# First hand-scheduled version of the fused attention, layer-norm and top-2 mixture-of-experts kernel, with grouped token dispatch and manual semaphores on five engines

A Trainium2 kernel in raw Bass, reviewed for correctness before it was run.

## The reference

~~~python
import numpy as np
import jax
import jax.numpy as jnp
def _softmax(x, axis=-1):
    return jax.nn.softmax(x, axis=axis)
def _gelu(x):
    return jax.nn.gelu(x, approximate=True)
def _silu(x):
    return jax.nn.silu(x)
def _sigmoid(x):
    return jax.nn.sigmoid(x)
def _layernorm(x, axis=-1, eps=1e-05):
    m = jnp.mean(x, axis=axis, keepdims=True)
    v = jnp.var(x, axis=axis, keepdims=True)
    return (x - m) / jnp.sqrt(v + eps)
def _scatter_add(tgt, idx, src, axis=0):
    return tgt.at[idx].add(src)
def _segment_sum(src, seg, n):
    return jax.ops.segment_sum(src, seg, n)
kernel_name = 'mk_seq_postln_d1_jaxref_r8_83b021'
def setup_inputs(seed: int=0):
    np.random.seed(seed)
    _w = jnp.asarray
    def _L0_attn_setup():
        import jax, jax.numpy as jnp
        import numpy as np
        B, S, D = (4, 256, 128)
        def _xavier(key, shape):
            bound = float(np.sqrt(6.0 / (shape[0] + shape[1])))
            return jax.random.uniform(key, shape, dtype=jnp.float32, minval=-bound, maxval=bound)
        key = jax.random.key(seed)
        k0, k1, k2, k3 = jax.random.split(key, 4)
        return {'embeddings': jax.random.normal(k0, (B, S, D), dtype=jnp.float32), 'W_Q': _xavier(k1, (D, D)), 'W_K': _xavier(k2, (D, D)), 'W_V': _xavier(k3, (D, D))}
    _L0_attn_in = _L0_attn_setup()
    def _L0_ffn_setup():
        import jax, jax.numpy as jnp
        import numpy as np
        TOP_K = 2
        TEMP = 0.9
        EPS = 1e-05
        B, S, D, F, E = (2, 256, 128, 512, 8)
        def _moe_forward(x, gate_w, gate_b, w1, b1, w2, b2, ln_g, ln_b):
            logits = (x @ gate_w + gate_b) / TEMP
            topk_vals, topk_idx = jax.lax.top_k(logits, TOP_K)
            keep = jax.nn.one_hot(topk_idx, E, dtype=jnp.bool_).any(-2)
            masked = jnp.where(keep, logits, -jnp.inf)
            gate_probs = jax.nn.softmax(masked, axis=-1)
            h = jnp.einsum('bsd,edf->bsef', x, w1) + b1
            h = jax.nn.gelu(h, approximate=False)
            expert_out = jnp.einsum('bsef,efd->bsed', h, w2) + b2
            out = jnp.einsum('bse,bsed->bsd', gate_probs, expert_out)
            mu = out.mean(-1, keepdims=True)
            var = out.var(-1, keepdims=True)
            out = (out - mu) / jnp.sqrt(var + EPS) * ln_g + ln_b
            return out
        key = jax.random.key(seed)
        ks = jax.random.split(key, 4)
        scale_in = 1.0 / np.sqrt(D)
        scale_ff = 1.0 / np.sqrt(F)
        return {'x': jax.random.normal(ks[0], (B, S, D), jnp.float32), 'gate_w': jax.random.normal(ks[1], (D, E), jnp.float32) * scale_in, 'gate_b': jnp.zeros((E,), jnp.float32), 'w1': jax.random.normal(ks[2], (E, D, F), jnp.float32) * scale_in, 'b1': jnp.zeros((E, F), jnp.float32), 'w2': jax.random.normal(ks[3], (E, F, D), jnp.float32) * scale_ff, 'b2': jnp.zeros((E, D), jnp.float32), 'ln_g': jnp.ones((D,), jnp.float32), 'ln_b': jnp.zeros((D,), jnp.float32)}
    _L0_ffn_in = _L0_ffn_setup()
    _d = {'L0_attn_embeddings': _L0_attn_in['embeddings'], 'L0_attn_W_Q': _L0_attn_in['W_Q'], 'L0_attn_W_K': _L0_attn_in['W_K'], 'L0_attn_W_V': _L0_attn_in['W_V'], 'L0_ffn_gate_w': _L0_ffn_in['gate_w'], 'L0_ffn_gate_b': _L0_ffn_in['gate_b'], 'L0_ffn_w1': _L0_ffn_in['w1'], 'L0_ffn_b1': _L0_ffn_in['b1'], 'L0_ffn_w2': _L0_ffn_in['w2'], 'L0_ffn_b2': _L0_ffn_in['b2'], 'L0_ffn_ln_g': _L0_ffn_in['ln_g'], 'L0_ffn_ln_b': _L0_ffn_in['ln_b']}
    _x0 = _d['L0_attn_embeddings']
    _d['L0_attn_embeddings'] = jax.random.normal(jax.random.fold_in(jax.random.key(seed), 1), (8, 512, 128), dtype=_x0.dtype)
    del _x0
    return _d
def reference(L0_attn_embeddings, L0_attn_W_Q, L0_attn_W_K, L0_attn_W_V, L0_ffn_gate_w, L0_ffn_gate_b, L0_ffn_w1, L0_ffn_b1, L0_ffn_w2, L0_ffn_b2, L0_ffn_ln_g, L0_ffn_ln_b):
    def _L0_attn_ref(embeddings, W_Q, W_K, W_V):
        import jax, jax.numpy as jnp
        import numpy as np
        B, S, D = (4, 256, 128)
        def _xavier(key, shape):
            bound = float(np.sqrt(6.0 / (shape[0] + shape[1])))
            return jax.random.uniform(key, shape, dtype=jnp.float32, minval=-bound, maxval=bound)
        _, seq_len, d = embeddings.shape
        Q = embeddings @ W_Q
        K = embeddings @ W_K
        V = embeddings @ W_V
        scale = 1.0 / jnp.sqrt(jnp.float32(d))
        scores = jnp.einsum('bqd,bkd->bqk', Q, K) * scale
        causal = jnp.tril(jnp.ones((seq_len, seq_len), dtype=bool))
        scores = jnp.where(causal[None, :, :], scores, -jnp.inf)
        probs = jax.nn.softmax(scores, axis=-1)
        return jnp.einsum('bqk,bkd->bqd', probs, V)
    def _L0_ffn_ref(x, gate_w, gate_b, w1, b1, w2, b2, ln_g, ln_b):
        import jax, jax.numpy as jnp
        import numpy as np
        TOP_K = 2
        TEMP = 0.9
        EPS = 1e-05
        B, S, D, F, E = (2, 256, 128, 512, 8)
        def _moe_forward(x, gate_w, gate_b, w1, b1, w2, b2, ln_g, ln_b):
            logits = (x @ gate_w + gate_b) / TEMP
            topk_vals, topk_idx = jax.lax.top_k(logits, TOP_K)
            keep = jax.nn.one_hot(topk_idx, E, dtype=jnp.bool_).any(-2)
            masked = jnp.where(keep, logits, -jnp.inf)
            gate_probs = jax.nn.softmax(masked, axis=-1)
            h = jnp.einsum('bsd,edf->bsef', x, w1) + b1
            h = jax.nn.gelu(h, approximate=False)
            expert_out = jnp.einsum('bsef,efd->bsed', h, w2) + b2
            out = jnp.einsum('bse,bsed->bsd', gate_probs, expert_out)
            mu = out.mean(-1, keepdims=True)
            var = out.var(-1, keepdims=True)
            out = (out - mu) / jnp.sqrt(var + EPS) * ln_g + ln_b
            return out
        return _moe_forward(x, gate_w, gate_b, w1, b1, w2, b2, ln_g, ln_b)
    x = L0_attn_embeddings
    x = _layernorm(x + _L0_attn_ref(x, L0_attn_W_Q, L0_attn_W_K, L0_attn_W_V), axis=-1)
    x = _layernorm(x + _L0_ffn_ref(x, L0_ffn_gate_w, L0_ffn_gate_b, L0_ffn_w1, L0_ffn_b1, L0_ffn_w2, L0_ffn_b2, L0_ffn_ln_g, L0_ffn_ln_b), axis=-1)
    return x
_drawn_inputs = setup_inputs
def setup_inputs(seed=0):
    import zlib
    import numpy as np
    out = dict(_drawn_inputs(seed))
    spreads = {'L0_ffn_gate_b': (0.0, 0.1),
     'L0_ffn_b1': (0.0, 0.1),
     'L0_ffn_b2': (0.0, 0.1),
     'L0_ffn_ln_g': (1.0, 0.2),
     'L0_ffn_ln_b': (0.0, 0.1)}
    factors = {}
    for name, (base, spread) in spreads.items():
        noise = np.random.default_rng([zlib.crc32(name.encode()), seed]).standard_normal(out[name].shape)
        drawn = base * np.exp(spread * noise) if base else spread * noise
        out[name] = jnp.asarray(drawn.astype(out[name].dtype))
    for name, factor in factors.items():
        out[name] = (out[name] * factor).astype(out[name].dtype)
    return out
~~~

## The kernel

A first version; none has passed the check yet.

The kernel computes causal attention and the first layer norm one batch at a time, pipelined across the engines. It then routes each token to its two best experts by scattering rows into expert-sorted slot tiles in DRAM. Routing runs in two groups of 3 and 5 batches, so the first group's dispatch overlaps the remaining attention. Expert matmuls use fp16 high and low halves with weights scaled by 64. Results are scattered back, summed in pairs and normalised twice, with one counting semaphore for each hand-over.

~~~python
from contextlib import ExitStack
import concourse.bass as bass
from concourse import mybir
F32 = mybir.dt.float32
F16 = mybir.dt.float16
BF16 = mybir.dt.bfloat16
I32 = mybir.dt.int32
U32 = mybir.dt.uint32
ALU = mybir.AluOpType
ACT = mybir.ActivationFunctionType
AX = mybir.AxisListType
P = 128
GROUPS = (3, 5)
UNROLL = 4
LAG = 2
TEMPERATURE = 0.9
EPS = 1e-5
WSCALE = 64.0
MASKED = -1e30
RSQRT_MAGIC = float(0x5F3759DF)
NEWTON = 3
def moe_block(nc, emb, W_Q, W_K, W_V, gate_w, gate_b, w1, b1, w2, b2, ln_g, ln_b, out):
    B, S, D = emb.shape
    E, _, F = w1.shape
    TB = S // P
    NT = B * TB
    N = NT * P
    FC = F // P
    TOPK = 2
    SCALE = float(D) ** -0.5
    assert D == P and TB == 4 and sum(GROUPS) == B and E == 8
    group_tiles, group_first, group_b0 = [], [], []
    for g, nb in enumerate(GROUPS):
        need = nb * TB * TOPK + E - 1
        group_first.append(sum(group_tiles))
        group_b0.append(sum(GROUPS[:g]))
        group_tiles.append((need + UNROLL - 1) // UNROLL * UNROLL)
    J = sum(group_tiles)
    PREFILL = J // B
    assert J % B == 0
    ROW = D + 2
    GATE, BACK = D, D + 1
    slots = nc.dram_tensor("slots", [J * P, ROW], F32, kind="Internal").ap()
    returned = nc.dram_tensor("returned", [TOPK * N + J * P, D], F32, kind="Internal").ap()
    ctx = ExitStack()
    with ctx:
        def sb(name, shape, dt=F32):
            return ctx.enter_context(nc.sbuf_tensor(name, shape, dt))
        def sem(name):
            return ctx.enter_context(nc.semaphore(name))
        ident = sb("ident", [P, P])
        ident_h = sb("ident_h", [P, P], F16)
        ident_b = sb("ident_b", [P, P], BF16)
        mask = sb("mask", [P, P], BF16)
        before = sb("before", [P, P], F16)
        ones_h = sb("ones_h", [P, P], F16)
        ones = sb("ones", [P, 64])
        expert_id = sb("expert_id", [P, E])
        tile_start = sb("tile_start", [1, max(group_tiles)])
        wq, wk, wv = (sb(n, [P, D]) for n in ("wq", "wk", "wv"))
        wqkT = sb("wqkT", [P, 2 * D])
        mqk = sb("mqk", [P, D])
        x_in = sb("x_in", [P, TB, D])
        x_res = sb("x_res", [P, TB, D])
        xT = sb("xT", [P, S])
        gT = sb("gT", [P, S])
        v = sb("v", [P, TB, D])
        OFF = [P * i * (i + 1) // 2 for i in range(TB + 1)]
        probs = sb("probs", [P, OFF[TB]])
        probsT = sb("probsT", [P, OFF[TB]])
        rowmax = sb("rowmax", [P, NT])
        negmax = sb("negmax", [P, NT])
        rowsum = sb("rowsum", [P, NT])
        rinv = sb("rinv", [P, TB])
        z = sb("z", [P, TB, D])
        stats = sb("stats", [P, TB, 6])
        moments = sb("moments", [P, TB, 2])
        rstd = sb("rstd", [P, TB])
        var, square = sb("var", [P, TB]), sb("square", [P, TB])
        xn = sb("xn", [P, TB, D])
        xnT = sb("xnT", [P, S])
        x_halves = sb("x_halves", [P, TB, 2 * D], F16)
        x1b = sb("x1b", [P, NT, D])
        gw = sb("gw", [P, E])
        gb = sb("gb", [P, E])
        lng = sb("lng", [P, D])
        lnb = sb("lnb", [P, D])
        logits = sb("logits", [P, TB, E])
        top = sb("top", [P, TB, E])
        topi = sb("topi", [P, TB, E], U32)
        topf = sb("topf", [P, TB, TOPK])
        gap = sb("gap", [P, NT])
        egap = sb("egap", [P, NT])
        p1 = sb("p1", [P, NT])
        chosen = sb("chosen", [P, TOPK, NT, E], F16)
        NG = max(GROUPS) * TB * TOPK
        total = sb("total", [P, NG, E])
        running = sb("running", [P, NG, E])
        place = sb("place", [P, NG, E])
        padded_i = sb("padded_i", [P, E], I32)
        padded = sb("padded", [P, E])
        ends = sb("ends", [P, E])
        base = sb("base", [P, E])
        slot_f = sb("slot_f", [P, NG])
        slot_of = sb("slot_of", [P, len(GROUPS), NG], U32)
        passed = sb("passed", [1, max(group_tiles), E])
        passed_n = sb("passed_n", [1, max(group_tiles)])
        expert_of = sb("expert_of", [1, LAG + J + 2], I32)
        rows = sb("rows", [P, TOPK, NT, ROW])
        w1f = sb("w1f", [P, F])
        w2f = sb("w2f", [P, F])
        w1h, w1l = sb("w1h", [P, E * F], F16), sb("w1l", [P, E * F], F16)
        w2h, w2l = sb("w2h", [P, E * F], F16), sb("w2l", [P, E * F], F16)
        BW = F + D
        HI, LO = 0, 32
        bias = sb("bias", [P, E * BW], F16)
        bias_f = sb("bias_f", [LO + 1, BW])
        bias_t = sb("bias_t", [LO + 1, BW], F16)
        slot_x = sb("slot_x", [P, UNROLL, D])
        slot_meta = sb("slot_meta", [P, J, 2])
        slot_xT = sb("slot_xT", [P, 2, 2 * P], F16)
        h = sb("h", [P, 2, F])
        hh, hl = sb("hh", [P, UNROLL, F], F16), sb("hl", [P, UNROLL, F], F16)
        y = sb("y", [P, J, ROW])
        ya, yb = x_in, x_res
        stats2 = sb("stats2", [P, TB, 6])
        moments2 = sb("moments2", [P, TB, 2])
        rstd2 = sb("rstd2", [P, TB])
        res = probs[:, 0:2 * S].rearrange("p (i t d) -> p i t d", i=2, t=TB)
        bank = [ctx.enter_context(nc.psum_tensor(f"bank{i}", [P, 512], F32)) for i in range(8)]
        A0, A1, S01, S2, S3, T0, T1, O = bank
        score = [S01[:, 0:P], S01[:, P:3 * P], S2[:, 0:3 * P], S3[:, 0:4 * P]]
        route = T1
        psT, psH, psY = (A0, A1), (S2, S3), (T0, T1)
        const_ready = sem("const_ready")
        ones_ready = sem("ones_ready")
        w_loaded = sem("w_loaded")
        small_loaded = sem("small_loaded")
        x_in_loaded = sem("x_in_loaded")
        x_res_loaded = sem("x_res_loaded")
        ew_loaded = sem("ew_loaded")
        prefilled = sem("prefilled")
        wT_psum, wT_ready = sem("wT_psum"), sem("wT_ready")
        m_psum, m_ready = sem("m_psum"), sem("m_ready")
        xT_psum, xT_ready = sem("xT_psum"), sem("xT_ready")
        g_psum, g_ready = sem("g_psum"), sem("g_ready")
        v_psum, v_ready = sem("v_psum"), sem("v_ready")
        scores_psum, negmax_ready = sem("scores_psum"), sem("negmax_ready")
        rowmax_ready = sem("rowmax_ready")
        probs_ready = sem("probs_ready")
        pT_psum, pT_act, pT_dve = sem("pT_psum"), sem("pT_act"), sem("pT_dve")
        attn_psum, attn_read = sem("attn_psum"), sem("attn_read")
        dve_step = sem("dve_step")
        xn_ready, xnT_psum, xnT_ready = sem("xn_ready"), sem("xnT_psum"), sem("xnT_ready")
        halves_ready, rows_copied = sem("halves_ready"), sem("rows_copied")
        x1b_ready = sem("x1b_ready")
        logits_psum, logits_read = sem("logits_psum"), sem("logits_read")
        chosen_ready = sem("chosen_ready")
        route_psum, route_read = sem("route_psum"), sem("route_read")
        egap_ready, gap_ready = sem("egap_ready"), sem("gap_ready")
        dispatch_ready = sem("dispatch_ready")
        dispatched = [sem(f"dispatched{g}") for g in range(len(GROUPS))]
        ws_ready = sem("ws_ready")
        wh_ready, wl_ready = sem("wh_ready"), sem("wl_ready")
        slot_loaded = [sem(f"slot_loaded{s}") for s in range(UNROLL)]
        meta_loaded = sem("meta_loaded")
        slotT_psum, slotT_ready = sem("slotT_psum"), sem("slotT_ready")
        h_psum, gelu_ready, h_split = sem("h_psum"), sem("gelu_ready"), sem("h_split")
        hh_ready = sem("hh_ready")
        y_psum, y_ready = sem("y_psum"), sem("y_ready")
        y_returned = [sem(f"y_returned{g}") for g in range(len(GROUPS))]
        pair_loaded, pair_used = sem("pair_loaded"), sem("pair_used")
        res_ready, stored = sem("res_ready"), [sem(f"stored{i}") for i in range(2)]
        NCONST = 12
        UNITS = 3
        UNIT = [(0, 1), (2,), (3,)]
        block = ctx.enter_context(nc.Block())
        emb_t = emb.rearrange("b (t p) d -> b p t d", p=P)
        out_t = out.rearrange("b (t p) d -> b p t d", p=P)
        def at(x, b, n):
            return bass.ds(b * n, n)
        @block.sync
        def _(sp):
            def batch_loads(b, first=False):
                if not first:
                    sp.wait_ge(xT_psum, b)
                sp.dma_start(x_in[:], emb_t[b] if first else
                             emb_t[bass.ds(b, 1)].rearrange("a p t d -> (a p) t d")).then_inc(x_in_loaded, 16)
                if first:
                    sp.dma_start(wq[:], W_Q).then_inc(w_loaded, 16)
                    sp.dma_start(wk[:], W_K).then_inc(w_loaded, 16)
                    sp.dma_start(wv[:], W_V).then_inc(w_loaded, 16)
                    sp.dma_start(gw[:], gate_w).then_inc(small_loaded, 16)
                    sp.dma_start(gb[:], gate_b.rearrange("(a e) -> a e", a=1).broadcast_to([P, E])).then_inc(small_loaded, 16)
                    sp.dma_start(lng[:], ln_g.rearrange("(a e) -> a e", a=1).broadcast_to([P, D])).then_inc(small_loaded, 16)
                    sp.dma_start(lnb[:], ln_b.rearrange("(a e) -> a e", a=1).broadcast_to([P, D])).then_inc(small_loaded, 16)
                if not first:
                    sp.wait_ge(attn_read, b)
                sp.dma_start(x_res[:], emb_t[b] if first else
                             emb_t[bass.ds(b, 1)].rearrange("a p t d -> (a p) t d")).then_inc(x_res_loaded, 16)
                if not first:
                    sp.wait_ge(wl_ready, 3 * b)
                sp.dma_start(w1f[:], w1[bass.ds(b, 1)].rearrange("a p f -> (a p) f")).then_inc(ew_loaded, 16)
                sp.dma_start(w2f[:].rearrange("p (c d) -> p c d", c=FC),
                             w2[bass.ds(b, 1)].rearrange("a (c p) d -> p (a c) d", p=P)).then_inc(ew_loaded, 16)
                for r in (HI, LO):
                    sp.dma_start(bias_f[r:r + 1, 0:F], b1[bass.ds(b, 1)]).then_inc(ew_loaded, 16)
                    sp.dma_start(bias_f[r:r + 1, F:BW], b2[bass.ds(b, 1)]).then_inc(ew_loaded, 16)
                if first:
                    sp.wait_ge(const_ready, NCONST)
                sp.dma_start(slots[bass.ds(b * (PREFILL * P), PREFILL * P), :].rearrange("(j p) w -> p j w", p=P),
                             y[:, bass.ds(b * PREFILL, PREFILL), :]).then_inc(prefilled, 16)
            batch_loads(0, first=True)
            with sp.Fori(1, B) as b:
                batch_loads(b)
            for g in range(len(GROUPS)):
                sp.wait_ge(dispatched[g], 16 * TOPK * GROUPS[g] * TB)
                i0, i1 = group_first[g] // UNROLL, (group_first[g] + group_tiles[g]) // UNROLL
                def slot_loads(i, first=False):
                    if not first:
                        sp.wait_ge(meta_loaded, 16 * i)
                    sp.dma_start(slot_meta[:, bass.ds(i * UNROLL, UNROLL), :],
                                 slots[bass.ds(i * (UNROLL * P), UNROLL * P), GATE:ROW]
                                 .rearrange("(j p) w -> p j w", p=P)).then_inc(meta_loaded, 16)
                    for s in range(UNROLL):
                        if not first:
                            sp.wait_ge(slotT_psum, i * UNROLL + (s - UNROLL + 1))
                        sp.dma_start(slot_x[:, s, :], slots[bass.ds(i * (UNROLL * P) + s * P, P), 0:D]).then_inc(slot_loaded[s], 16)
                if i0 == 0:
                    slot_loads(0, first=True)
                    i0 = 1
                with sp.Fori(i0, i1) as i:
                    slot_loads(i)
            for g in range(len(GROUPS)):
                sp.wait_ge(y_returned[g], 16 * group_tiles[g])
                for b in range(group_b0[g], group_b0[g] + GROUPS[g]):
                    if b:
                        sp.wait_ge(pair_used, b)
                    for k, buf in ((0, ya), (1, yb)):
                        r0 = k * N + b * S
                        sp.dma_start(buf[:], returned[r0:r0 + S, :].rearrange("(t p) d -> p t d", p=P)).then_inc(pair_loaded, 16)
            for i in range(2):
                sp.wait_ge(stored[i], 16 * (B // 2))
        @block.tensor
        def _(pe):
            def transpose_x(b):
                pe.wait_ge(x_in_loaded, (b + 1) * 16)
                if not isinstance(b, int) or b:
                    pe.wait_ge(v_ready, b)
                for t in range(TB):
                    m = nc.tensor.transpose(A0[:, t * P:(t + 1) * P], x_in[:, t, :], ident[:])
                m.then_inc(xT_psum, 1)
            def project_g(b):
                pe.wait_ge(xT_ready, b + 1)
                nc.tensor.matmul(A0[:], mqk[:], xT[:], start=True, stop=True).then_inc(g_psum, 1)
            def project_v(b):
                pe.wait_ge(g_ready, b + 1)
                for t in range(TB):
                    m = nc.tensor.matmul(A0[:, t * P:(t + 1) * P], xT[:, t * P:(t + 1) * P], wv[:], start=True, stop=True)
                m.then_inc(v_psum, 1)
            def scores(b):
                pe.wait_ge(g_ready, b + 1)
                if not isinstance(b, int) or b:
                    pe.wait_ge(probs_ready, b * UNITS)
                for u in range(UNITS):
                    for i in UNIT[u]:
                        nc.tensor.matmul(score[i], gT[:, i * P:(i + 1) * P], xT[:, 0:(i + 1) * P], start=True, stop=False)
                        m = nc.tensor.matmul(score[i][:, i * P:(i + 1) * P], ident_b[:], mask[:], start=False, stop=True)
                    m.then_inc(scores_psum, 1)
            def transpose_probs(b, u):
                bk = (T0, T1, T0)[u]
                pe.wait_ge(probs_ready, b * UNITS + (u + 1))
                if u == 2:
                    pe.wait_ge(pT_act, b * 2 + 1)
                elif u == 0:
                    if not isinstance(b, int) or b:
                        pe.wait_ge(pT_act, b * 2)
                elif not isinstance(b, int) or b:
                    pe.wait_ge(pT_dve, b)
                o0 = OFF[UNIT[u][0]]
                for i in UNIT[u]:
                    for j in range(i + 1):
                        o = OFF[i] + j * P
                        m = nc.tensor.transpose(bk[:, o - o0:o - o0 + P], probs[:, o:o + P], ident[:])
                m.then_inc(pT_psum, 1)
            def weigh_values(b, u):
                if u == 1:
                    pe.wait_ge(pT_dve, b + 1)
                else:
                    pe.wait_ge(pT_act, b * 2 + (1 if u == 0 else 2))
                if u == 0:
                    pe.wait_ge(v_ready, b + 1)
                    if not isinstance(b, int) or b:
                        pe.wait_ge(attn_read, b)
                for i in UNIT[u]:
                    for j in range(i + 1):
                        o = OFF[i] + j * P
                        m = nc.tensor.matmul(O[:, i * P:(i + 1) * P], probsT[:, o:o + P], v[:, j, :],
                                             start=(j == 0), stop=(j == i))
                if u == UNITS - 1:
                    m.then_inc(attn_psum, 1)
            def transpose_xn(b):
                pe.wait_ge(xn_ready, b + 1)
                if not isinstance(b, int) or b:
                    pe.wait_ge(logits_read, b)
                for t in range(TB):
                    m = nc.tensor.transpose(A1[:, t * P:(t + 1) * P], xn[:, t, :], ident[:])
                m.then_inc(xnT_psum, 1)
            def gate(b):
                pe.wait_ge(xnT_ready, b + 1)
                for t in range(TB):
                    m = nc.tensor.matmul(A1[:, t * E:(t + 1) * E], xnT[:, t * P:(t + 1) * P], gw[:], start=True, stop=True)
                m.then_inc(logits_psum, 1)
            def step(b, first=False, last=False):
                if not last:
                    transpose_x(b + 1)
                if not first:
                    transpose_xn(b - 1)
                if not last:
                    project_g(b + 1)
                if not first:
                    gate(b - 1)
                transpose_probs(b, 0)
                transpose_probs(b, 1)
                weigh_values(b, 0)
                transpose_probs(b, 2)
                weigh_values(b, 1)
                weigh_values(b, 2)
                if not last:
                    project_v(b + 1)
                    scores(b + 1)
            def prefix_sums(g):
                last_b = group_b0[g] + GROUPS[g]
                pe.wait_ge(chosen_ready, last_b)
                pe.wait_ge(pT_dve, min(last_b + 2, B))
                t0, n = group_b0[g] * TB, GROUPS[g] * TB
                picked = chosen[:, :, t0:t0 + n, :].rearrange("p k t e -> p k (t e)")
                w = TOPK * n * E
                halves = (T1, O)
                if g:
                    pe.wait_ge(attn_read, last_b)
                else:
                    pe.wait_ge(attn_read, last_b + 2)
                nc.tensor.matmul(halves[0][:, 0:w].rearrange("p (k c) -> p k c", k=TOPK), before[:], picked, start=True, stop=True)
                nc.tensor.matmul(halves[1][:, 0:w].rearrange("p (k c) -> p k c", k=TOPK), ones_h[:], picked, start=True, stop=True).then_inc(route_psum, 1)
            pe.wait_ge(const_ready, NCONST)
            pe.wait_ge(w_loaded, 48)
            nc.tensor.transpose(A1[:, 0:P], wq[:], ident[:])
            nc.tensor.transpose(A1[:, P:2 * P], wk[:], ident[:]).then_inc(wT_psum, 1)
            transpose_x(0)
            pe.wait_ge(wT_ready, 1)
            nc.tensor.matmul(A1[:, 2 * P:3 * P], wqkT[:, 0:P], wqkT[:, P:2 * P], start=True, stop=True).then_inc(m_psum, 1)
            pe.wait_ge(m_ready, 1)
            pe.wait_ge(small_loaded, 64)
            project_g(0)
            project_v(0)
            scores(0)
            ROUTE_AT = group_b0[1] + 2
            step(0, first=True)
            with pe.Fori(1, ROUTE_AT) as b:
                step(b)
            prefix_sums(0)
            with pe.Fori(ROUTE_AT, B - 1) as b:
                step(b)
            step(B - 1, last=True)
            transpose_xn(B - 1)
            gate(B - 1)
            prefix_sums(1)
            pe.wait_ge(wl_ready, 3 * B)
            pe.wait_ge(wh_ready, 4 * B)
            pe.wait_ge(route_read, 2)
            pe.wait_ge(logits_read, B)
            def transpose_slots(i, s):
                j = i * UNROLL + s
                pe.wait_ge(slot_loaded[s], (i + 1) * 16)
                if not isinstance(j, int) or j >= 2:
                    pe.wait_ge(slotT_ready, j - 1)
                src = slot_x[:, s, :].bitcast(F16)
                dst = psT[s % 2][:, 0:P].bitcast(F16)
                for k in range(2):
                    m = nc.tensor.transpose(dst[:, k * P:(k + 1) * P], src[:, k * D:(k + 1) * D], ident_h[:])
                m.then_inc(slotT_psum, 1)
            def expand(i, s, e):
                j = i * UNROLL + s
                pe.wait_ge(slotT_ready, j + 1)
                if not isinstance(j, int) or j >= 2:
                    pe.wait_ge(gelu_ready, j - 1)
                xh, xl = slot_xT[:, s % 2, 0:P], slot_xT[:, s % 2, P:2 * P]
                for c in range(FC):
                    o = psH[s % 2][:, c * P:(c + 1) * P]
                    at_c = bass.ds(e * F + c * P, P)
                    nc.tensor.matmul(o, w1h[:, at_c], xh, start=True, stop=False)
                    nc.tensor.matmul(o, w1h[:, at_c], xl, start=False, stop=False)
                    nc.tensor.matmul(o, w1l[:, at_c], xh, start=False, stop=False)
                    m = nc.tensor.matmul(o, bias[:, bass.ds(e * BW + c * P, P)], ones_h[:], start=False, stop=True)
                m.then_inc(h_psum, 1)
            def contract(j, s, e):
                pe.wait_ge(h_split, j + 1)
                if not isinstance(j, int) or j >= 2:
                    pe.wait_ge(y_ready, j - 1)
                o = psY[s % 2][:, 0:D]
                for c in range(FC):
                    at_c = bass.ds(e * F + c * D, D)
                    a, b_ = hh[:, s, c * P:(c + 1) * P], hl[:, s, c * P:(c + 1) * P]
                    nc.tensor.matmul(o, a, w2h[:, at_c], start=(c == 0), stop=False)
                    nc.tensor.matmul(o, a, w2l[:, at_c], start=False, stop=False)
                    nc.tensor.matmul(o, b_, w2h[:, at_c], start=False, stop=False)
                nc.tensor.matmul(o, ones_h[:], bias[:, bass.ds(e * BW + F, D)], start=False, stop=True).then_inc(y_psum, 1)
            def expert_numbers(i):
                return [pe.value_load(expert_of[0:1, bass.ds(i * UNROLL + k, 1)], min_val=0, max_val=E - 1)
                        for k in range(UNROLL + LAG)]
            def body(i):
                e = expert_numbers(i)
                for s in range(UNROLL):
                    transpose_slots(i, s)
                    if not isinstance(i, int) or s >= LAG:
                        contract(i * UNROLL + s - LAG, (s - LAG) % UNROLL, e[s])
                    expand(i, s, e[s + LAG])
            body(0)
            with pe.Fori(1, J // UNROLL) as i:
                body(i)
            e = expert_numbers(J // UNROLL - 0) if False else None
            for s in range(LAG):
                j = J - LAG + s
                contract(j, j % UNROLL, pe.value_load(expert_of[0:1, j + LAG:j + LAG + 1], min_val=0, max_val=E - 1))
        @block.scalar
        def _(act):
            def copy_g(b):
                act.wait_ge(g_psum, b + 1)
                nc.scalar.activation(gT[:], A0[:], ACT.Copy).then_inc(g_ready, 1)
            def copy_v(b):
                act.wait_ge(v_psum, b + 1)
                nc.scalar.activation(v[:].rearrange("p t d -> p (t d)"), A0[:], ACT.Copy).then_inc(v_ready, 1)
            def copy_xnT(b):
                act.wait_ge(xnT_psum, b + 1)
                nc.scalar.activation(xnT[:], A1[:], ACT.Copy).then_inc(xnT_ready, 1)
            def copy_probsT(b, u):
                act.wait_ge(pT_psum, b * UNITS + (u + 1))
                a, n = OFF[UNIT[u][0]], OFF[UNIT[u][-1] + 1] - OFF[UNIT[u][0]]
                nc.scalar.activation(probsT[:, a:a + n], T0[:, 0:n], ACT.Copy).then_inc(pT_act, 1)
            def exponentials(b):
                for u in range(UNITS):
                    act.wait_ge(negmax_ready, b * UNITS + (u + 1))
                    for i in UNIT[u]:
                        col = bass.ds(b * TB + i, 1)
                        m = nc.scalar.activation(probs[:, OFF[i]:OFF[i + 1]], score[i], ACT.Exp,
                                                 bias=negmax[:, col], scale=SCALE, accum_out=rowsum[:, col])
                    m.then_inc(probs_ready, 1)
            def weights_high(b):
                act.wait_ge(ew_loaded, b * 96 + 96)
                for w in (w1f[:], w2f[:], bias_f[LO:LO + 1, :]):
                    m = nc.scalar.activation(w, w, ACT.Copy, scale=WSCALE)
                m.then_inc(ws_ready, 1)
                act.wait_ge(ws_ready, b + 1)
                if not isinstance(b, int) or b:
                    act.wait_ge(wl_ready, b * 3)
                for high, w in ((w1h[:, bass.ds(b * F, F)], w1f[:]), (w2h[:, bass.ds(b * F, F)], w2f[:]),
                                (bias_t[LO:LO + 1, :], bias_f[LO:LO + 1, :])):
                    nc.scalar.activation(high, w, ACT.Copy).then_inc(wh_ready, 1)
                nc.scalar.activation(bias[HI:HI + 1, bass.ds(b * BW, BW)], bias_f[HI:HI + 1, :], ACT.Copy,
                                     scale=WSCALE).then_inc(wh_ready, 1)
            def step(b, first=False, last=False):
                if not first:
                    copy_xnT(b - 1)
                if not last:
                    copy_g(b + 1)
                copy_probsT(b, 0)
                copy_probsT(b, 2)
                if not last:
                    copy_v(b + 1)
                    exponentials(b + 1)
                weights_high(b)
            def gate_exp(g):
                t0, n = group_b0[g] * TB, GROUPS[g] * TB
                act.wait_ge(gap_ready, g + 1)
                nc.scalar.activation(egap[:, t0:t0 + n], gap[:, t0:t0 + n], ACT.Exp,
                                     scale=1.0 / TEMPERATURE).then_inc(egap_ready, 1)
            act.wait_ge(const_ready, NCONST)
            act.wait_ge(wT_psum, 1)
            nc.scalar.activation(wqkT[:], A1[:, 0:2 * P], ACT.Copy).then_inc(wT_ready, 1)
            act.wait_ge(m_psum, 1)
            nc.scalar.activation(mqk[:], A1[:, 2 * P:3 * P], ACT.Copy).then_inc(m_ready, 1)
            copy_g(0)
            copy_v(0)
            exponentials(0)
            step(0, first=True)
            ROUTE_AT = group_b0[1] + 2
            with act.Fori(1, ROUTE_AT) as b:
                step(b)
            gate_exp(0)
            with act.Fori(ROUTE_AT, B - 1) as b:
                step(b)
            step(B - 1, last=True)
            copy_xnT(B - 1)
            gate_exp(1)
            def body(i):
                for s in range(UNROLL):
                    j = i * UNROLL + s
                    act.wait_ge(slotT_psum, j + 1)
                    if not isinstance(j, int) or j >= 2:
                        act.wait_ge(h_psum, j - 1)
                    nc.scalar.activation(slot_xT[:, s % 2, :], psT[s % 2][:, 0:P].bitcast(F16), ACT.Copy).then_inc(slotT_ready, 1)
                    act.wait_ge(h_psum, j + 1)
                    if not isinstance(j, int) or j >= 2:
                        act.wait_ge(h_split, j - 1)
                    nc.scalar.activation(h[:, s % 2, :], psH[s % 2][:], ACT.Gelu, scale=1.0 / WSCALE).then_inc(gelu_ready, 1)
            body(0)
            with act.Fori(1, J // UNROLL) as i:
                body(i)
            for b in range(B):
                act.wait_ge(res_ready, b + 1)
                act.dma_start(out_t[b], res[:, b % 2]).then_inc(stored[b % 2], 16)
        @block.vector
        def _(dve):
            chain = [0]
            def link(ins):
                chain[0] += 1
                ins.then_inc(dve_step, 1)
                dve.wait_ge(dve_step, chain[0])
            def copy_xT(b):
                dve.wait_ge(xT_psum, b + 1)
                nc.vector.tensor_copy(xT[:], A0[:]).then_inc(xT_ready, 1)
            def maxima(b):
                for u in range(UNITS):
                    dve.wait_ge(scores_psum, b * UNITS + (u + 1))
                    for i in UNIT[u]:
                        m = nc.vector.reduce_max(rowmax[:, bass.ds(b * TB + i, 1)], score[i], AX.X)
                    m.then_inc(rowmax_ready, 1)
                    dve.wait_ge(rowmax_ready, b * UNITS + (u + 1))
                    cols = bass.ds(b * TB + UNIT[u][0], len(UNIT[u]))
                    nc.vector.tensor_scalar(negmax[:, cols], rowmax[:, cols], -SCALE, None, ALU.mult).then_inc(negmax_ready, 1)
            def copy_probsT(b):
                dve.wait_ge(pT_psum, b * UNITS + 2)
                a, n = OFF[2], OFF[3] - OFF[2]
                nc.vector.tensor_copy(probsT[:, a:a + n], T1[:, 0:n]).then_inc(pT_dve, 1)
            def settle(ins=None):
                dve.drain()
            def residual(b):
                lk = settle
                dve.wait_ge(attn_psum, b + 1)
                lk(nc.vector.reciprocal(rinv[:], rowsum[:, bass.ds(b * TB, TB)]))
                dve.wait_ge(x_res_loaded, (b + 1) * 16)
                for t in range(TB):
                    m = nc.vector.scalar_tensor_tensor(out=z[:, t, :], in0=O[:, t * P:(t + 1) * P], scalar=rinv[:, t:t + 1],
                                                       in1=x_res[:, t, :],
                                                       op0=ALU.mult, op1=ALU.add)
                m.then_inc(attn_read, 1)
            def norm_stats(lk, src, st, mo, rs):
                for t in range(TB):
                    m = nc.vector.bn_stats(st[:, t, :], src[:, t, :])
                lk(m)
                for t in range(TB):
                    m = nc.vector.bn_aggr(mo[:, t, :], st[:, t, :])
                lk(m)
                v3 = var[:].rearrange("p (t a) -> p t a", a=1)
                lk(nc.vector.tensor_scalar(v3, mo[:, :, 1:2], EPS, None, ALU.add))
                lk(nc.vector.tensor_scalar(rs[:].bitcast(I32), var[:].bitcast(I32), -0.5, RSQRT_MAGIC, ALU.mult, ALU.add))
                for _ in range(NEWTON):
                    lk(nc.vector.tensor_tensor(square[:], rs[:], rs[:], ALU.mult))
                    lk(nc.vector.scalar_tensor_tensor(out=square[:], in0=square[:], scalar=-0.5, in1=var[:], op0=ALU.mult, op1=ALU.mult))
                    lk(nc.vector.scalar_tensor_tensor(out=rs[:], in0=square[:], scalar=1.5, in1=rs[:], op0=ALU.add, op1=ALU.mult))
            def norm(b):
                lk = settle
                dve.wait_ge(attn_read, b + 1)
                norm_stats(lk, z, stats, moments, rstd)
                if not isinstance(b, int) or b:
                    dve.wait_ge(xnT_psum, b)
                    dve.wait_ge(x1b_ready, b)
                for t in range(TB):
                    m = nc.vector.tensor_scalar(xn[:, t, :], z[:, t, :], moments[:, t, 0:1], rstd[:, t:t + 1],
                                                ALU.subtract, ALU.mult)
                m.then_inc(xn_ready, 1)
                dve.wait_ge(xn_ready, b + 1)
                if not isinstance(b, int) or b:
                    dve.wait_ge(rows_copied, b * 2)
                xh, xl = x_halves[:, :, 0:D], x_halves[:, :, D:2 * D]
                nc.vector.tensor_copy(xh, xn[:]).then_inc(halves_ready, 1)
                dve.wait_ge(halves_ready, b * 2 + 1)
                nc.vector.tensor_tensor(xl, xn[:], xh, ALU.subtract).then_inc(halves_ready, 1)
            def choose(b):
                lk = settle
                dve.wait_ge(logits_psum, b + 1)
                nc.vector.tensor_tensor(logits[:], A1[:, 0:TB * E].rearrange("p (t e) -> p t e", t=TB),
                                        gb[:].rearrange("p (a e) -> p a e", a=1).broadcast_to([P, TB, E]), ALU.add).then_inc(logits_read, 1)
                dve.wait_ge(logits_read, b + 1)
                for t in range(TB):
                    m = nc.vector.max(top[:, t, :], logits[:, t, :])
                lk(m)
                for t in range(TB):
                    m = nc.vector.max_index(topi[:, t, :], top[:, t, :], logits[:, t, :])
                lk(m)
                lk(nc.vector.tensor_copy(topf[:], topi[:, :, 0:TOPK]))
                lk(nc.vector.tensor_tensor(gap[:, bass.ds(b * TB, TB)].rearrange("p (t a) -> p t a", a=1),
                                           top[:, :, 1:2], top[:, :, 0:1], ALU.subtract))
                for k in range(TOPK):
                    m = nc.vector.tensor_tensor(
                        chosen[:, k, bass.ds(b * TB, TB), :],
                        expert_id[:].rearrange("p (a e) -> p a e", a=1).broadcast_to([P, TB, E]),
                        topf[:, :, k:k + 1].broadcast_to([P, TB, E]), ALU.is_equal)
                    if k == 0:
                        lk(m)
                m.then_inc(chosen_ready, 1)
            def step(b, first=False, last=False):
                if not last:
                    copy_xT(b + 1)
                copy_probsT(b)
                residual(b)
                if not last:
                    maxima(b + 1)
                norm(b)
                if not first:
                    choose(b - 1)
            def assign(g):
                t0, n = group_b0[g] * TB, GROUPS[g] * TB
                m, w = TOPK * n, TOPK * n * E
                nc.vector.tensor_scalar(gap[:, t0:t0 + n], gap[:, t0:t0 + n], 1.0, None, ALU.mult).then_inc(gap_ready, 1)
                dve.wait_ge(route_psum, g + 1)
                pre, tot = T1[:, 0:w], O[:, 0:w]
                flat = lambda x: x[:, 0:m, :].rearrange("p m e -> p (m e)")
                link(nc.vector.tensor_copy(flat(total), tot))
                for e in range(E):
                    ins = nc.vector.tensor_tensor_scan(running[:, 0:m, e], ones[:, 0:m], total[:, 0:m, e], 0.0,
                                                       ALU.mult, ALU.add)
                link(ins)
                link(nc.vector.tensor_scalar(padded_i[:], running[:, m - 1, :], float(P - 1), None, ALU.add))
                link(nc.vector.tensor_scalar(padded_i[:], padded_i[:], -P, None, ALU.bitwise_and))
                link(nc.vector.tensor_copy(padded[:], padded_i[:]))
                link(nc.vector.tensor_tensor_scan(ends[:], ones[:, 0:E], padded[:], 0.0, ALU.mult, ALU.add))
                link(nc.vector.tensor_tensor(base[:], ends[:], padded[:], ALU.subtract))
                link(nc.vector.tensor_tensor(flat(place), pre, flat(running), ALU.add))
                link(nc.vector.tensor_tensor(flat(place), flat(place), flat(total), ALU.subtract))
                link(nc.vector.tensor_tensor(place[:, 0:m, :], place[:, 0:m, :],
                                             base[:].rearrange("p (a e) -> p a e", a=1).broadcast_to([P, m, E]), ALU.add))
                for k in range(TOPK):
                    ins = nc.vector.tensor_tensor(place[:, k * n:(k + 1) * n, :], place[:, k * n:(k + 1) * n, :],
                                                  chosen[:, k, t0:t0 + n, :], ALU.mult)
                link(ins)
                link(nc.vector.tensor_reduce(slot_f[:, 0:m], place[:, 0:m, :], AX.X, ALU.add))
                link(nc.vector.tensor_scalar(slot_of[:, g, 0:m], slot_f[:, 0:m], float(group_first[g] * P), None, ALU.add))
                nt = group_tiles[g]
                link(nc.vector.tensor_tensor(passed[:, 0:nt, :],
                                             tile_start[:, 0:nt].rearrange("p (t a) -> p t a", a=1).broadcast_to([1, nt, E]),
                                             ends[0:1, :].rearrange("p (a e) -> p a e", a=1).broadcast_to([1, nt, E]), ALU.is_ge))
                link(nc.vector.tensor_reduce(passed_n[:, 0:nt], passed[:, 0:nt, :], AX.X, ALU.add))
                j0 = LAG + group_first[g]
                link(nc.vector.tensor_scalar(expert_of[:, j0:j0 + nt], passed_n[:, 0:nt], float(E - 1), None, ALU.min))
                dve.wait_ge(egap_ready, g + 1)
                link(nc.vector.tensor_scalar(p1[:, t0:t0 + n], egap[:, t0:t0 + n], WSCALE, WSCALE, ALU.mult, ALU.add))
                link(nc.vector.reciprocal(p1[:, t0:t0 + n], p1[:, t0:t0 + n]))
                col = lambda k: rows[:, k, t0:t0 + n, GATE]
                nc.vector.tensor_copy(col(0), p1[:, t0:t0 + n])
                link(nc.vector.tensor_tensor(col(1), p1[:, t0:t0 + n], egap[:, t0:t0 + n], ALU.mult))
                nc.vector.tensor_scalar(gap[:, t0:t0 + n], egap[:, t0:t0 + n], 1.0, None, ALU.mult).then_inc(dispatch_ready, 1)
                dve.wait_ge(dispatch_ready, g + 1)
                nc.vector.memset(rinv[0:1, 0:1], 0.0).then_inc(route_read, 1)
            nc.vector.memset(ones[:], 1.0).then_inc(ones_ready, 1)
            dve.wait_ge(ones_ready, 1)
            dve.wait_ge(small_loaded, 64)
            dve.wait_ge(const_ready, NCONST)
            copy_xT(0)
            maxima(0)
            ROUTE_AT = group_b0[1] + 2
            step(0, first=True)
            with dve.Fori(1, ROUTE_AT) as b:
                step(b)
            assign(0)
            with dve.Fori(ROUTE_AT, B - 1) as b:
                step(b)
            step(B - 1, last=True)
            choose(B - 1)
            assign(1)
            def split(i, s):
                j = i * UNROLL + s
                dve.wait_ge(gelu_ready, j + 1)
                nc.vector.tensor_copy(hh[:, s, :], h[:, s % 2, :]).then_inc(hh_ready, 1)
                dve.wait_ge(hh_ready, j + 1)
                nc.vector.tensor_tensor(hl[:, s, :], h[:, s % 2, :], hh[:, s, :], ALU.subtract).then_inc(h_split, 1)
            def weigh(j, s):
                dve.wait_ge(y_psum, j + 1)
                nc.vector.tensor_scalar(y[:, bass.ds(j, 1), 0:D].rearrange("p a d -> p (a d)"), psY[s % 2][:, 0:D],
                                        slot_meta[:, bass.ds(j, 1), 0:1].rearrange("p a d -> p (a d)"), None, ALU.mult).then_inc(y_ready, 1)
            def body(i):
                dve.wait_ge(meta_loaded, (i + 1) * 16)
                for s in range(UNROLL):
                    if not isinstance(i, int) or s >= LAG:
                        weigh(i * UNROLL + s - LAG, (s - LAG) % UNROLL)
                    split(i, s)
            body(0)
            with dve.Fori(1, J // UNROLL) as i:
                body(i)
            for s in range(LAG):
                weigh(J - LAG + s, (J - LAG + s) % UNROLL)
            for b in range(B):
                dve.wait_ge(pair_loaded, 32 * (b + 1))
                link(nc.vector.tensor_tensor(z[:], ya[:], yb[:], ALU.add))
                norm_stats(link, z, stats, moments, rstd)
                for t in range(TB):
                    ins = nc.vector.tensor_scalar(z[:, t, :], z[:, t, :], moments[:, t, 0:1], rstd[:, t:t + 1],
                                                  ALU.subtract, ALU.mult)
                link(ins)
                link(nc.vector.tensor_tensor(z[:], z[:], lng[:].rearrange("p (a d) -> p a d", a=1).broadcast_to([P, TB, D]), ALU.mult))
                nc.vector.tensor_tensor(z[:], z[:], x1b[:, b * TB:(b + 1) * TB, :], ALU.add).then_inc(pair_used, 1)
                dve.wait_ge(pair_used, b + 1)
                norm_stats(link, z, stats2, moments2, rstd2)
                if b >= 2:
                    dve.wait_ge(stored[b % 2], 16 * (b // 2))
                for t in range(TB):
                    ins = nc.vector.tensor_scalar(res[:, b % 2, t, :], z[:, t, :], moments2[:, t, 0:1], rstd2[:, t:t + 1],
                                                  ALU.subtract, ALU.mult)
                ins.then_inc(res_ready, 1)
        @block.gpsimd
        def _(pool):
            made = sem("made")
            g = nc.gpsimd
            g.memset(ident[:], 0.0).then_inc(made, 1)
            g.memset(mask[:], 0.0).then_inc(made, 1)
            g.memset(before[:], 1.0).then_inc(made, 1)
            g.memset(ones_h[:], 1.0).then_inc(const_ready, 1)
            pool.wait_ge(made, 3)
            g.affine_select(out=ident[:], in_=ident[:], compare_op=ALU.not_equal, fill=1.0, base=0,
                            pattern=[[-1, P]], channel_multiplier=1).then_inc(const_ready, 1)
            g.affine_select(out=mask[:], in_=mask[:], compare_op=ALU.is_ge, fill=MASKED, base=0,
                            pattern=[[-1, P]], channel_multiplier=1).then_inc(const_ready, 1)
            g.affine_select(out=before[:], in_=before[:], compare_op=ALU.is_gt, fill=0.0, base=0,
                            pattern=[[1, P]], channel_multiplier=-1).then_inc(const_ready, 1)
            pool.wait_ge(const_ready, 4)
            g.tensor_copy(ident_h[:], ident[:]).then_inc(const_ready, 1)
            g.tensor_copy(ident_b[:], ident[:]).then_inc(const_ready, 1)
            g.iota(expert_id[:], [[1, E]], base=0, channel_multiplier=0, allow_small_or_imprecise_dtypes=True).then_inc(const_ready, 1)
            g.iota(tile_start[:], [[P, max(group_tiles)]], base=0, channel_multiplier=0,
                   allow_small_or_imprecise_dtypes=True).then_inc(const_ready, 1)
            g.iota(rows[:, :, :, BACK].bitcast(I32), [[N, TOPK], [P, NT]], base=0, channel_multiplier=1).then_inc(const_ready, 1)
            g.memset(y[:], 0.0).then_inc(made, 1)
            pool.wait_ge(made, 4)
            g.iota(y[:, :, BACK].bitcast(I32), [[P, J]], base=TOPK * N, channel_multiplier=1).then_inc(const_ready, 1)
            g.memset(expert_of[:], 0).then_inc(const_ready, 1)
            g.memset(bias[:], 0.0).then_inc(const_ready, 1)
            def weights_low(b):
                pool.wait_ge(wh_ready, b * 4 + 4)
                for low, w, high in ((w1l[:, bass.ds(b * F, F)], w1f[:], w1h[:, bass.ds(b * F, F)]),
                                     (w2l[:, bass.ds(b * F, F)], w2f[:], w2h[:, bass.ds(b * F, F)]),
                                     (bias[LO:LO + 1, bass.ds(b * BW, BW)], bias_f[LO:LO + 1, :], bias_t[LO:LO + 1, :])):
                    g.tensor_tensor(low, w, high, ALU.subtract).then_inc(wl_ready, 1)
            def keep(b):
                pool.wait_ge(xn_ready, b + 1)
                tiles = bass.ds(b * TB, TB)
                g.tensor_tensor(x1b[:, tiles, :], xn[:], lnb[:].rearrange("p (a d) -> p a d", a=1).broadcast_to([P, TB, D]),
                                ALU.add).then_inc(x1b_ready, 1)
                pool.wait_ge(halves_ready, b * 2 + 2)
                for k in range(TOPK):
                    g.tensor_copy(rows[:, k, tiles, 0:D], x_halves[:].bitcast(F32)).then_inc(rows_copied, 1)
            def dispatch(gr):
                pool.wait_ge(dispatch_ready, gr + 1)
                pool.wait_ge(prefilled, 16 * B if gr else 16 * -(-group_tiles[0] // PREFILL))
                n = GROUPS[gr] * TB
                for t in range(n):
                    for k in range(TOPK):
                        c = k * n + t
                        g.indirect_dma_start(slots, bass.IndirectOffsetOnAxis(ap=slot_of[:, gr, c:c + 1], axis=0),
                                             rows[:, k, group_b0[gr] * TB + t, :], None).then_inc(dispatched[gr], 16)
            pool.wait_ge(small_loaded, 64)
            last_a = group_b0[1] + 1
            with pool.Fori(0, last_a + 1) as b:
                keep(b)
                weights_low(b)
            dispatch(0)
            with pool.Fori(last_a + 1, B) as b:
                keep(b)
                weights_low(b)
            dispatch(1)
            for gr in range(len(GROUPS)):
                for j in range(group_first[gr], group_first[gr] + group_tiles[gr]):
                    pool.wait_ge(y_ready, j + 1)
                    g.indirect_dma_start(returned, bass.IndirectOffsetOnAxis(ap=slot_meta[:, j, 1:2].bitcast(U32), axis=0),
                                         y[:, j, 0:D], None).then_inc(y_returned[gr], 16)
_INS = ["L0_attn_embeddings", "L0_attn_W_Q", "L0_attn_W_K", "L0_attn_W_V", "L0_ffn_gate_w", "L0_ffn_gate_b",
        "L0_ffn_w1", "L0_ffn_b1", "L0_ffn_w2", "L0_ffn_b2", "L0_ffn_ln_g", "L0_ffn_ln_b"]
def kernel(**inputs):
    import numpy as _np
    import concourse.bacc as _bacc
    from concourse import mybir as _mybir
    from concourse.bass_utils import run_bass_kernel_spmd as _run
    nc = _bacc.Bacc("TRN2", target_bir_lowering=False, num_devices=1)
    arrays, args = {}, []
    for name in _INS:
        a = _np.ascontiguousarray(inputs[name])
        arrays[f"in_{name}_dram"] = a
        args.append(nc.dram_tensor(f"in_{name}_dram", a.shape, _mybir.dt.from_np(a.dtype), kind="ExternalInput").ap())
    shape = arrays["in_L0_attn_embeddings_dram"].shape
    args.append(nc.dram_tensor("out_0_dram", shape, _mybir.dt.float32, kind="ExternalOutput").ap())
    moe_block(nc, *args)
    r = _run(nc, [arrays], core_ids=[0])
    return r.results[0]["out_0_dram"]
~~~

## The check

The check is the build for the chip, then a run in the instruction-level simulator with its race detector on. The run must end, and the outputs must be finite and agree with the reference within bounds. The ways it can end:

A. it passes
B. a data race: two accesses to the same memory (SBUF, PSUM or DRAM) that nothing orders, a PSUM bank conflict among them
C. a semaphore race: a wait that different increments can meet, or an increment or clear that is not ordered with a wait and can change what the wait sees
D. deadlock or hang: instructions wait on each other for ever, whether the build finds the cycle, the simulator stops, or the run times out
E. NaN or inf turns up in an output or on the way
F. wrong values: finite, but they differ from the reference by more than the check allows
G. a read of memory that was never written or still holds another tile's data, or an access out of bounds
H. the build refuses the kernel: no space, an operand or instruction that the hardware rules do not allow, or a check of the builder such as low-precision accumulation
I. the chip stops the program with an error

## The review, before the run

**Sizes.** B=8, TB=4, NT=32, `group_tiles`=(32, 48), J=80, `PREFILL`=10. SBUF comes to about 202 KB per partition, below the roughly 208 KiB usable. All eight PSUM banks are used.

**PSUM, checked safe.**
- A0 cycles through `xT_ready`, `g_ready` and `v_ready`. A1 cycles through `xnT_ready` and `logits_read`.
- The score banks wait for `probs_ready` at 3b. T0 and T1 wait for `pT_act` and `pT_dve`, and O waits for `attn_read`.
- `prefix_sums(0)` borrows T1 and O, and step 5 does not wait for `route_read`. It is still closed: `project_g(6)` needs `copy_xT(6)`, which follows `assign(0)` on DVE.
- In the slot phase psT, psH and psY alternate, each guarded two tiles back.

**Counts, checked safe.**
- `const_ready` reaches 12.
- `ew_loaded` gains 96 per batch, and its reload waits for `wl_ready` at 3b.
- `slot_loaded[s]`, `meta_loaded` and `stored[b % 2]` each have the previous DMA observed before the next is issued, and `pair_loaded` has the previous batch's two.
- `dispatched` and `y_returned` are split by group and waited for at their full totals.
- No cycle appears among the engines through step(7), both `assign` calls, or the slot loop.

**Indices and numerics, checked safe.**
- `mqk` is WQ·WKᵀ, and the mask keeps k ≤ q.
- Experts sit at `LAG + j`, and both `expand` and `contract` read that entry.
- Slot counts need at most 31 and 47 tiles. Padding rows carry gate 0 and unique return rows.
- The factor 64 cancels in GELU's scale and in `p1`.
- The inverse square root gets three Newton steps.

**Least trusted: `prefilled`.** SP issues eight prefill DMAs, one per batch, all with `.then_inc(prefilled, 16)`. Nothing on SP waits for one before issuing the next.

`dispatch(0)` waits for `16 * -(-group_tiles[0] // PREFILL)`, which is 64, and means prefills 0 to 3. By then Pool has run `weights_low(4)`. That needed batch 4's weight loads, which SP issues just before prefill 4. Prefill 5 needs only `wl_ready` ≥ 15, which that same trip supplies. So prefills 4 and 5 can be counting while Pool waits for 64.

The doubt is whether the value can be made of 0, 1, 2 and 4, or of partial counts, with prefill 3 unfinished. The Trainium skill page "DMA: Bandwidth & Descriptors" says completion is not FIFO per issuing engine. It also says that two DMAs in flight on one semaphore can satisfy a wait meant for the earlier one.

Prefill 3 writes slot rows 3840–5119, and group 0 owns rows 0–4095. If so, a late prefill could overwrite dispatched rows 3840–4095. The same wait also protects `y` tiles 30 and 31 from DVE's later overwrite. The wait for 128 before `dispatch(1)` is sound because it is the full total. Every other intermediate DMA wait in the file is split or serialised; this one is not.

**Second doubt: `rows` of batch 7.** Pool's `tensor_copy` writes these rows and increments `rows_copied` to 16. DVE's largest wait on it is `b * 2` = 14. `dispatch(1)` waits only for `dispatch_ready` and `prefilled`, so only Pool program order separates the copy from the DMA's read. Batches up to 6 are covered through DVE. This could be reported as a data race, but later than `dispatch(0)`.

**Smaller doubts.**
- `dve.drain()` is the only order for some same-engine dependencies inside the loops.
- Pointer scalars take register offsets, such as `negmax[:, col]`.
- `bitwise_and` takes the immediate `-P`.
- For `i` ≥ 1 the mask matmul, with `stop=True`, writes only part of the columns its score group opened.

**Chances.** A 13%, B 18%, C 47%, D 4%, E 2%, F 5%, G 2%, H 8%, I 1%.

Forecast: C.

## The result

The version failed with a data race.

~~~text
RaceCondition: Serialization hazard (Pool instruction with Q7 core 2 reading SBUF partitions 32-47 then Pool instruction with Q7 core 0 reading SBUF partitions 32-47): the earlier instruction is Pool instruction #26 and engine Pool is only synchronized with Pool instructions through #21 when the current instruction issues; two Q7 cores both reading, or both writing, the same 16 SBUF partitions at the same time can corrupt data and hang the Pool engine (seen on trn2 hardware). Make the Pool engine wait for the earlier instruction's completion before it issues the current one.
Earlier instruction:
I-3603 :  PL TensorTensor out=[dt.float16@w2l_set:R[Pool_tmp_3606][[4096, 128], [1, 512]]] in=[dt.float32@w2f_set:[[512, 128], [1, 512]], dt.float16@w2h_set:R[Pool_tmp_3604][[4096, 128], [1, 512]]] op=AluOpType.subtract  update:S[wl_ready]++1
Current instruction:
I-3608 :  PL TensorTensor out=[dt.float16@bias_set:R[Pool_tmp_3615][[5120, 1], [1, 640]]] in=[dt.float32@bias_f_set+20480:[[640, 1], [1, 640]], dt.float16@bias_t_set+20480:[[640, 1], [1, 640]]] op=AluOpType.subtract  update:S[wl_ready]++1
~~~

## The repair

A later version passed the same check. Against the failing version:

~~~diff
--- before.py
+++ after.py
@@ -164,6 +164,7 @@
         wh_ready, wl_ready = sem("wh_ready"), sem("wl_ready")
         slot_loaded = [sem(f"slot_loaded{s}") for s in range(UNROLL)]
         meta_loaded = sem("meta_loaded")
+        wait_held = sem("wait_held")
         slotT_psum, slotT_ready = sem("slotT_psum"), sem("slotT_ready")
         h_psum, gelu_ready, h_split = sem("h_psum"), sem("gelu_ready"), sem("h_split")
         hh_ready = sem("hh_ready")
@@ -222,10 +223,12 @@
                     sp.dma_start(slot_meta[:, bass.ds(i * UNROLL, UNROLL), :],
                                  slots[bass.ds(i * (UNROLL * P), UNROLL * P), GATE:ROW]
                                  .rearrange("(j p) w -> p j w", p=P)).then_inc(meta_loaded, 16)
+                    first_slot = i * (UNROLL * P) if first else sp.snap(i * (UNROLL * P))
                     for s in range(UNROLL):
                         if not first:
                             sp.wait_ge(slotT_psum, i * UNROLL + (s - UNROLL + 1))
-                        sp.dma_start(slot_x[:, s, :], slots[bass.ds(i * (UNROLL * P) + s * P, P), 0:D]).then_inc(slot_loaded[s], 16)
+                            sp.sem_inc(wait_held, 1)
+                        sp.dma_start(slot_x[:, s, :], slots[bass.ds(first_slot + s * P, P), 0:D]).then_inc(slot_loaded[s], 16)
                 if i0 == 0:
                     slot_loads(0, first=True)
                     i0 = 1
@@ -582,7 +585,7 @@
                 dve.wait_ge(logits_psum, b + 1)
                 nc.vector.tensor_tensor(logits[:], A1[:, 0:TB * E].rearrange("p (t e) -> p t e", t=TB),
                                         gb[:].rearrange("p (a e) -> p a e", a=1).broadcast_to([P, TB, E]), ALU.add).then_inc(logits_read, 1)
-                dve.wait_ge(logits_read, b + 1)
+                settle()
                 for t in range(TB):
                     m = nc.vector.max(top[:, t, :], logits[:, t, :])
                 lk(m)
@@ -691,6 +694,8 @@
             for s in range(LAG):
                 weigh(J - LAG + s, (J - LAG + s) % UNROLL)
             for b in range(B):
+                if b:
+                    dve.wait_ge(res_ready, b)
                 dve.wait_ge(pair_loaded, 32 * (b + 1))
                 link(nc.vector.tensor_tensor(z[:], ya[:], yb[:], ALU.add))
                 norm_stats(link, z, stats, moments, rstd)
@@ -737,10 +742,12 @@
             g.memset(bias[:], 0.0).then_inc(const_ready, 1)
             def weights_low(b):
                 pool.wait_ge(wh_ready, b * 4 + 4)
-                for low, w, high in ((w1l[:, bass.ds(b * F, F)], w1f[:], w1h[:, bass.ds(b * F, F)]),
-                                     (w2l[:, bass.ds(b * F, F)], w2f[:], w2h[:, bass.ds(b * F, F)]),
-                                     (bias[LO:LO + 1, bass.ds(b * BW, BW)], bias_f[LO:LO + 1, :], bias_t[LO:LO + 1, :])):
-                    g.tensor_tensor(low, w, high, ALU.subtract).then_inc(wl_ready, 1)
+                g.tensor_tensor(w1l[:, bass.ds(b * F, F)], w1f[:], w1h[:, bass.ds(b * F, F)], ALU.subtract).then_inc(wl_ready, 1)
+                g.tensor_tensor(w2l[:, bass.ds(b * F, F)], w2f[:], w2h[:, bass.ds(b * F, F)], ALU.subtract).then_inc(wl_ready, 1)
+                pool.wait_ge(wl_ready, b * 3 + 2)
+                g.tensor_tensor(bias[LO:LO + 1, bass.ds(b * BW, BW)], bias_f[LO:LO + 1, :], bias_t[LO:LO + 1, :],
+                                ALU.subtract).then_inc(wl_ready, 1)
+                pool.wait_ge(wl_ready, b * 3 + 3)
             def keep(b):
                 pool.wait_ge(xn_ready, b + 1)
                 tiles = bass.ds(b * TB, TB)
@@ -752,6 +759,7 @@
             def dispatch(gr):
                 pool.wait_ge(dispatch_ready, gr + 1)
                 pool.wait_ge(prefilled, 16 * B if gr else 16 * -(-group_tiles[0] // PREFILL))
+                pool.wait_ge(rows_copied, TOPK * (B if gr else last_a + 1))
                 n = GROUPS[gr] * TB
                 for t in range(n):
                     for k in range(TOPK):
@@ -761,12 +769,13 @@
             pool.wait_ge(small_loaded, 64)
             last_a = group_b0[1] + 1
             with pool.Fori(0, last_a + 1) as b:
+                weights_low(b)
                 keep(b)
+            dispatch(0)
+            pool.wait_ge(dispatched[0], 16 * TOPK * GROUPS[0] * TB)
+            with pool.Fori(last_a + 1, B) as b:
                 weights_low(b)
-            dispatch(0)
-            with pool.Fori(last_a + 1, B) as b:
                 keep(b)
-                weights_low(b)
             dispatch(1)
             for gr in range(len(GROUPS)):
                 for j in range(group_first[gr], group_first[gr] + group_tiles[gr]):
~~~

## Which parts matter

Each of these was run through the same check:

- the repair without its part at lines 228 to 585 (from `sp.dma_start(slot_x[:, s, :], slots[bass.ds(i * (UNROLL * P) + s * P, `) of the failing version: passed the check
- the repair without its part at lines 694 to 694 (from `dve.wait_ge(pair_loaded, 32 * (b + 1))`) of the failing version: failed with a data race ("RaceCondition: Single-core race (core 0) / WRITE(z) without proper synchronization with prior op READ(z) which is DVE instruction #765, but this WRITE is only synchronized with DVE instructions through #764. / Prior Instruction I-2967 : DVE TensorScalarPtr wait:S[dve_step]>=67 out=[dt.float32@probs_set:[[1280, 128], [1, 128]]] in=[dt.float32@z_set:[[512, 128], [1, 128]], dt.float32@moments2_set:[[8, 128], [1, 1]], dt.float32@rstd2_set:[[4, 128], [1, 1]]] op0=AluOpType.subtract reverse0=False op1=AluOpType.mult reverse1=False apply_transpose=False is_tens")
- only the part of the repair at lines 167 to 167 (from `slotT_psum, slotT_ready = sem("slotT_psum"), sem("slotT_ready")`) of the failing version: failed with a data race, as before
- only the part of the repair at lines 225 to 225 (from `for s in range(UNROLL):`) of the failing version: failed with a data race, as before
- only the part of the repair at lines 694 to 694 (from `dve.wait_ge(pair_loaded, 32 * (b + 1))`) of the failing version: failed with a data race, as before
- only the part of the repair at lines 740 to 743 (from `for low, w, high in ((w1l[:, bass.ds(b * F, F)], w1f[:], w1h[:, bass.d`) of the failing version: failed with a data race, as before

## Why

**The fault.** `weights_low` issues three Pool subtractions in one loop, with nothing between them:

`g.tensor_tensor(low, w, high, ALU.subtract).then_inc(wl_ready, 1)`

The first two, for `w1l` and `w2l`, cover 128 partitions. The third covers one row, `bias[LO:LO + 1, ...]`, with `LO` = 32. The message's `[[4096, 128], [1, 512]]` and `[[5120, 1], [1, 640]]` are the second and third.

The message names the cores. In the 128-partition instruction, core 2 reads partitions 32-47. In the one-row instruction starting at partition 32, core 0 reads those same partitions. The first two subtractions do not conflict in this way, since both start at partition 0 and cover all 128 partitions.

Program order does not separate the cores. The Trainium skill page "GPSIMD Engine Reference" says a core starts the next Pool instruction as soon as its own share of the last is finished. Core 0 may therefore start the bias row while core 2 is still in the `w2l` instruction.

**The numbers.** The message has instruction #26 unfinished and Pool synchronised only through #21, a gap of five. A trip issues exactly five Pool instructions before the bias row: the `x1b` add, two `rows` copies, `w1l` and `w2l`. So #21 is the last one before the trip.

The trip's waits on `xn_ready`, `halves_ready` and `wh_ready` come from DVE and ACT. Those engines had waited only for earlier Pool work: `const_ready` in the first trip, and later `x1b_ready` at `b`, `rows_copied` at `b * 2` and `wl_ready` at `b * 3`, all raised by earlier trips. The message does not say which trip it caught.

**What removes it.** The rewritten `weights_low` has two new waits:
- `pool.wait_ge(wl_ready, b * 3 + 2)` holds the bias row until `w2l` is complete.
- `pool.wait_ge(wl_ready, b * 3 + 3)` keeps later 128-partition work from meeting an unfinished bias row.

Pool alone raises `wl_ready`, and earlier trips leave it at 3b. The waits therefore mean completion of exactly these instructions. This is a cure, not a silencing. The repair without this part was not run.

**It is not enough.** This part alone still failed with a data race; the message of that run is not printed.

At least one more race was present. At the end of the last DVE loop, `res` is computed from `z` and raises `res_ready`. DVE does not wait for that before the next trip writes `z[:]` with `ya` + `yb`. The repair without `dve.wait_ge(res_ready, b)` failed on `WRITE(z)`.

That message's `dve_step` value of 67 places the read. Two `assign` calls give 19 links each, 38 in all, and one output trip gives 29. The read is in trip b = 0, and the write is the one that opens trip 1. The added wait orders them, so that part is needed.

**What has nothing to do with it.** The repair without lines 228 to 585 passed. The `wait_held` increment, the use of `first_slot` and the change from `logits_read` to `settle()` were not needed. The declaration of `wait_held` and the `snap` line, each alone, did not help.

**Not settled.** Three changes were not run separately: the new `rows_copied` wait in `dispatch`, the `dispatched[0]` wait, and the swapped order of `keep` and `weights_low`. The code shows that the `rows_copied` wait orders the `rows` copies before the DMAs that read them. Whether the check would have demanded it is not known.

## On a chip

The tool message says that two cores both reading, or both writing, the same 16 partitions at once can corrupt data and hang the Pool engine, "seen on trn2 hardware", so the quoted fault could do harm on a chip. This rests on that message alone: the skill page warns of reading what another core wrote, not of two reads. For the second race, on `z`, nothing shown says what a chip would do.

## The review in hindsight

The review forecast C and gave B 18%; the reported race is not in it. It handled `weights_low` as a count and as a mark of Pool's progress: "its reload waits for `wl_ready` at 3b". That count is right between engines, but the review did not ask whether the three Pool instructions behind it could follow one another freely. Its same-engine doubts went to `dve.drain()` and to the Pool copies of batch 7's `rows`, not to these three.

The code shows two 128-partition subtractions, then a one-row operand at `LO` = 32, with no `pool.wait_ge` between. The skill page assigns each core fixed partitions, so it does not by itself say that core 0 would serve row 32. That comes from the message. The changed start partition was still a reason to stop there.

It also did not follow `z` through the last loop, where `res_ready` is raised and DVE never waits for it before `z` is rewritten. That needed no run: a few lines earlier, `dve.wait_ge(pair_used, b + 1)` makes DVE wait for its own write of `z` before it reads `z` again.

The main suspicion, `prefilled`, was not what the check reported. The repair leaves that wait unchanged and passes, which does not settle whether a chip would be safe. The second doubt, `rows` of batch 7, matches a wait that the repair adds, but no run isolates it.

## What to carry to other kernels

In hand-synchronised Pool code, list each run of consecutive Pool instructions with its start partition and row count. Where a one-row operand at partition 32 follows a 128-partition instruction, put a wait on the first one's completion between them, and another before full-width work resumes. At the end of every loop trip, ask which buffer the next trip overwrites and which wait covers its last reader, on the same engine too. One reported race may hide others: here the fix for the reported one alone still failed.
